# A change to a kernel

A Trainium2 kernel in raw Bass. Each change is traced through the code before it is run; then its result is given, and at the end why.

## The inputs

The reference program's inputs, by name, type and shape:

~~~text
L0_attn_x: float32 [1, 2048, 128]
L0_attn_ln_g: float32 [128]
L0_attn_ln_b: float32 [128]
L0_attn_w1_w: float32 [128, 128]
L0_attn_w1_b: float32 [128]
L0_attn_v1_w: float32 [128, 128]
L0_attn_v1_b: float32 [128]
L0_attn_w2_w: float32 [128, 128]
L0_attn_w2_b: float32 [128]
L0_attn_conv_w: float32 [128, 1, 3]
L0_attn_A_log: float32 [128, 16]
L0_attn_D_skip: float32 [128]
L0_attn_W_dt: float32 [128, 128]
L0_attn_b_dt: float32 [128]
L0_attn_W_B: float32 [128, 16]
L0_attn_W_C: float32 [128, 16]
L0_ffn_Wr: float32 [128, 8]
L0_ffn_br: float32 [8]
L0_ffn_W1: float32 [8, 128, 512]
L0_ffn_b1: float32 [8, 512]
L0_ffn_W2: float32 [8, 512, 128]
L0_ffn_b2: float32 [8, 128]
L0_c: float32 [1, 128]
L0_wmod: float32 [128, 768]
L1_attn_Wq: float32 [128, 128]
L1_attn_bq: float32 [128]
L1_attn_Wk: float32 [128, 128]
L1_attn_bk: float32 [128]
L1_attn_Wv: float32 [128, 128]
L1_attn_bv: float32 [128]
L1_attn_Wo: float32 [128, 128]
L1_attn_bo: float32 [128]
L1_ffn_router_w: float32 [8, 128]
L1_ffn_w1: float32 [8, 128, 512]
L1_ffn_w2: float32 [8, 512, 128]
L1_c: float32 [1, 128]
L1_wmod: float32 [128, 768]
~~~

## The kernel

This version passes the check below. Parts that the changes do not touch are left out, as marked.

~~~python
from contextlib import ExitStack
import numpy as np
import concourse.bass as bass
from concourse import mybir
F32 = mybir.dt.float32
BF16 = mybir.dt.bfloat16
ALU = mybir.AluOpType
ACT = mybir.ActivationFunctionType
AX = mybir.AxisListType
D = 128
L = 2048
C = 512
NC = L // C
TILES = L // 128
# ... lines 15 to 21 stand in the diff
COL = {n: i for i, n in enumerate(COLS)}
A_LOG = len(COLS)
NCOLS = A_LOG + NS
MATS = ["mean", "ident", "w1", "v1", "w2", "W_dt", "W_BC", "WqT", "WkT", "WvT", "WoT", "group", "rotate", "bv_rows"]
FIRST_MATS = 4
MAT = {n: i for i, n in enumerate(MATS)}
SA, CA, GA, SB, CB, GB = range(6)
# ... lines 29 to 34 left out
ROUNDS = 8
I32 = mybir.dt.int32
NH = 16
HD = D // NH
# ... lines 39 to 43 left out
SHIFT = 2
# ... lines 45 to 47 left out
PAIRED = 3 * HD
MAIN = 2 * PAIRED + 2 * HD
EXT = 64
# ... lines 51 to 53 left out
    for hf in range(2):
# ... lines 55 to 60 left out
RING = 3
# ... lines 62 to 64 left out
def entry(kt, hf, rows=True):
# ... lines 66 to 68 left out
def build(nc, xT_in, cols_in, mats_in, wmod_in, bcsel_in, router_in, digits_in, cos_in, sin_in, spread_in, moe_in, out):
    with ExitStack() as ctx:
# ... lines 71 to 75 left out
        def sem(name):
            return ctx.enter_context(nc.semaphore(name))
        psum = ctx.enter_context(nc.psum_tensor("psum", [128, 8, C], F32))
        def banks(b, n):
            return psum[:, b:b + n, :].rearrange("p b c -> p (b c)")
# ... lines 81 to 84 left out
        bcsel = sb("bcsel", [128, 2 * NS], BF16)
# ... lines 86 to 90 left out
        diag_skip = sb("diag_skip", [128, 128])
        eps_col = sb("eps_col", [128, 1])
        xT = sb("xT", [128, L])
        h0T = sb("h0T", [128, L])
# ... lines 95 to 102 left out
        def mat(name):
            return mats[:, MAT[name], :]
# ... lines 105 to 130 left out
        o_sb = sb("o_sb", [128, 2, C])
        sums = sb("sums", [128, SPAN])
        spread_sums = sb("spread_sums", [128, HD, 128])
        ssm_scope, ssm_sb = phase()
        x1pad = ssm_sb("x1pad", [128, L + 2])
        conv_a = ssm_sb("conv_a", [128, 2, C])
        conv_b = ssm_sb("conv_b", [128, 2, C])
        vT = ssm_sb("vT", [128, L])
        uT = ssm_sb("uT", [128, L])
        dt_x = ssm_sb("dt_x", [128, L])
        dt_z = ssm_sb("dt_z", [128, L])
        dt_w = ssm_sb("dt_w", [128, L])
        dt_ln = ssm_sb("dt_ln", [128, L])
        conv_y, bc_r1, dt_abs, dt_e, dt_r = h0T, normT, dt_z, dt_z, dt_ln
        dtT = ssm_sb("dtT", [128, L])
        dtuT = ssm_sb("dtuT", [128, L])
        bc_p1 = ssm_sb("bc_p1", [128, L], BF16)
        bc_p2 = ssm_sb("bc_p2", [128, L], BF16)
# ... lines 149 to 157 stand in the diff
        yvT = dt_x
        ssm_scope.close()
        moe_scope, moe_sb = phase()
        gate_eq = moe_sb("gate_eq", [128, L])
        gate_rank = moe_sb("gate_rank", [128, L])
        gate_valid = moe_sb("gate_valid", [128, L])
        gate_bc = moe_sb("gate_bc", [128, 2, L])
        hidden = moe_sb("hidden", [128, 2, HC, C])
        gated = moe_sb("gated", [128, 2, C])
        moe_acc = moe_sb("moe_acc", [128, L])
        early_out = moe_sb("early_out", [128, EARLY, L])
        moe_scope.close()
        attn_scope, attn_sb = phase()
        qkT = [attn_sb(n, [128, L]) for n in ("qT", "kT")]
        cosT = attn_sb("cosT", [128, L])
        sinT = attn_sb("sinT", [128, L])
        attn_scope.close()
        attn_scope, attn_sb = phase()
        probs = attn_sb("probs", [128, 4, L])
        qk_parts = [attn_sb(n, [128, 3, L], BF16) for n in ("q_parts", "k_parts")]
        rope_cos = attn_sb("rope_cos", [128, 2, C])
        rope_sin = attn_sb("rope_sin", [128, 2, C])
        qk_rest = attn_sb("qk_rest", [128, 2, C])
        q_stack = attn_sb("q_stack", [128, UN, 2, HALF], BF16)
        k_stack = attn_sb("k_stack", [128, UN, L], BF16)
        k_ext = [attn_sb("k_ext", [128, 2, L], BF16)[:],
                 ln_xc[:].bitcast(BF16).rearrange("p (u t) -> p u t", u=2)]
# ... lines 185 to 190 stand in the diff
        o_dram = nc.dram_tensor("o_dram", (128, NC, C), F32).ap()
        sums_dram = nc.dram_tensor("sums_dram", (NH, NC, C), F32).ap()
        params_in = sem("params_in")
        mats_loaded = sem("mats_loaded")
        x_in = [sem(f"x_in{c}") for c in range(NC)]
        wmod_loaded = sem("wmod_loaded")
# ... lines 197 to 225 left out
        dt_x_ready = sem("dt_x_ready")
        bc_p1_ready = sem("bc_p1_ready")
        bc_r1_ready = sem("bc_r1_ready")
        bc_p2_ready = sem("bc_p2_ready")
        bc_parts_ready = sem("bc_parts_ready")
        dt_abs_ready = sem("dt_abs_ready")
        dt_z_ready = sem("dt_z_ready")
        dt_w_ready = sem("dt_w_ready")
        dt_ln_ready = sem("dt_ln_ready")
        dt_e_ready = sem("dt_e_ready")
        dt_r_ready = sem("dt_r_ready")
        dt_ready = sem("dt_ready")
# ... lines 238 to 246 stand in the diff
        scan_done = sem("scan_done")
        carry_done = sem("carry_done")
        y_added = sem("y_added")
        yv_ready = sem("yv_ready")
        w2_ps = sem("w2_ps")
        w2_o_ready = sem("w2_o_ready")
# ... lines 253 to 274 left out
            m["gates_in"] = [sem(f"l{layer}_gates_in{k}") for k in range(2)]
            ms.append(m)
        block = ctx.enter_context(nc.Block())
        def ln_steps(first, count, *parts):
            for s in range(NC * first, NC * (first + count) + 3):
# ... lines 280 to 287 stand in the diff
            return t[:, hf * HALF:(hf + 1) * HALF]
        def side_rows(side):
            return slice(EXT * side, EXT * (side + 1))
        def load_q(eng, h, u):
            rows, stack = bass.ds(h * HD, HD), q_stack[:, u]
            for side in range(2):
                lo = EXT * side
                every = q_dram[rows, :, side].rearrange("i b f t -> (i b) (f t)")
                eng.dma_start(stack[lo:lo + 2 * PAIRED, 0, :], every.unsqueeze(0).to_broadcast([2, PAIRED, HALF])).then_inc(stack_in[u], 16)
                eng.dma_start(stack[lo + 2 * PAIRED:lo + MAIN, 0, :], q_dram[rows, 0:2, side].rearrange("i b f t -> i b (f t)")).then_inc(stack_in[u], 16)
                eng.dma_start(stack[lo + SHIFT:lo + SHIFT + HD, 1, :], q_dram[rows, 2, side].rearrange("i f t -> i (f t)")).then_inc(stack_in[u], 16)
        def load_k(eng, h, u):
            rows, stack, ext = bass.ds(h * HD, HD), k_stack[:, u, :], k_ext[u // 2][:, u % 2, :]
            for side in range(2):
                lo = EXT * side
                for a in range(3):
                    times = 3 if a < 2 else 2
                    at = lo + a * PAIRED
                    eng.dma_start(stack[at:at + times * HD], k_dram[rows, a, :].unsqueeze(1).to_broadcast([HD, times, L])).then_inc(stack_in[u], 16)
                eng.dma_start(ext[lo + SHIFT:lo + SHIFT + HD], k_dram[rows, 2, :]).then_inc(stack_in[u], 16)
        @block.sync
        def _(sp):
            sp.dma_start(cols[:], cols_in).then_inc(params_in, 16)
            sp.dma_start(mats[:, :FIRST_MATS], mats_in[:, :FIRST_MATS]).then_inc(params_in, 16)
            sp.dma_start(bcsel_f[:], bcsel_in).then_inc(params_in, 16)
            for c in range(NC):
                sp.dma_start(chunk(xT, c), chunk(xT_in, c)).then_inc(x_in[c], 16)
# ... lines 315 to 320 stand in the diff
                def weights(e, k):
                    at = bass.ds(e, 1)
                    sp.dma_start(w1s[:, k, :], w1_in[at].rearrange("o p f -> (o p) f")).then_inc(m["weights_in"][k], 16)
                    sp.dma_start(w2s[:, k, :, :], w2_in[at].rearrange("o p c d -> (o p) c d")).then_inc(m["weights_in"][k], 16)
                    if layer == 0:
                        b1_in, b2_in = moe_in[layer][2:]
                        sp.dma_start(b1s[:, k, :], b1_in[at].rearrange("o p c -> (o p) c")).then_inc(m["weights_in"][k], 16)
                        sp.dma_start(b2s[:, k, :], b2_in[at].rearrange("o p c -> (o p) c")).then_inc(m["weights_in"][k], 16)
                def gates(e, k):
                    sp.dma_start(gate_bc[:, k, :], gates_dram[layer][bass.ds(e, 1)].rearrange("o t -> (o t)").partition_broadcast(128)).then_inc(m["gates_in"][k], 16)
# ... lines 331 to 354 left out
            def attention():
# ... lines 356 to 359 left out
                for hf in range(2):
                    sp.wait_ge(lo_ready, 4 * hf + 4)
                    sp.wait_ge(mid_ready, 4 * hf + 4)
                    at = slice(hf * HALF, (hf + 1) * HALF)
                    for side in range(2):
                        c = 2 * hf + side
                        sp.dma_start(q_dram[:, :, side, hf, :], qk_parts[0][:, :, c * C:(c + 1) * C]).then_inc(parts_stored, 16)
                    sp.dma_start(k_dram[:, :, at], qk_parts[1][:, :, at]).then_inc(parts_stored, 16)
# ... lines 368 to 377 left out
                with sp.Fori(0, NH // UN - 1) as i:
                    for u in range(UN):
                        h = i * UN + u
                        sp.wait_ge(o_copied, h + 2)
                        store(u, sums_dram[bass.ds(h, 1)].rearrange("o j t -> (o j) t"), lambda j: o_dram[bass.ds(h * HD, HD), j, :])
# ... lines 383 to 385 left out
                for u in range(UN):
                    h = NH - UN + u
                    sp.wait_ge(o_copied, h + 2)
                    if u == 0:
                        for k in range(2):
                            sp.wait_ge(o_stored[k], 16 * STORES * (1 + h // 2))
                        sp.dma_start(sums[0:h * HD, :], sums_dram[0:h].rearrange("h j t -> (h j t)").rearrange("(p t) -> p t", t=SPAN)).then_inc(o_in, 16)
# ... lines 393 to 398 stand in the diff
            for c in range(NC):
                sp.wait_ge(ln_in_ready, 4 * NC + c + 1)
                sp.dma_start(chunk(out, c), chunk(xT, c)).then_inc(out_done, 16)
            sp.wait_ge(out_done, 16 * NC)
        @block.tensor
        def _(pe):
            mm = nc.tensor.matmul
            def modulation():
                pe.wait_ge(wmod_loaded, 16)
                pe.wait_ge(silu_c_ready, 1)
                for j in range(12):
                    i = mm(psum[:, 7, j:j + 1], wmod[:, j, :], silu_c[:, j // 6:j // 6 + 1],
                           start=True, stop=True)
                i.then_inc(mod_ps_ready, 1)
            def layer_norms(first, *sources):
                def mean(n):
# ... lines 415 to 419 left out
                    if k > first:
                        pe.wait_ge(ln_xc_ready, n - NC + 1)
                    mm(psum[:, c, :], mat("mean"), chunk(sources[k - first], c), start=True, stop=True).then_inc(ln_mean_ready, 1)
                    if n == 1:
                        modulation()
                def var(n):
# ... lines 426 to 429 left out
                    for t in range(TPC):
                        i = mm(psum[:, 4 + c, t:t + 1], ln_sq[:, c % 2, t * 128:(t + 1) * 128], mat("mean")[:, 0:1],
                               start=True, stop=True)
                    i.then_inc(ln_var_ready, 1)
                def spread_rstd(n):
                    c = n % NC
                    pe.wait_ge(ln_rstd_ready, n + 1)
                    for t in range(TPC):
                        i = mm(psum[:, 4 + c, t * 128:(t + 1) * 128],
                               ln_rstd[:, c % 2, t:t + 1].to_broadcast([128, 128]), mat("ident"), start=True, stop=True)
                    i.then_inc(ln_bc_ready, 1)
                ln_steps(first, len(sources), (var, 2), (spread_rstd, 3), (mean, 0))
            def ssm_inputs():
                for c in range(NC):
                    pe.wait_ge(normed_ready, c + 1)
                    mm(psum[:, c, :], mat("w1"), chunk(normT, c), start=True, stop=True).then_inc(x1_ps, 1)
                    mm(psum[:, 4 + c, :], mat("v1"), chunk(normT, c), start=True, stop=True).then_inc(v_ps, 1)
                pe.wait_ge(mats_loaded, 16)
                for c in range(NC):
                    pe.wait_ge(x1_ready, c + 1)
                    pe.wait_ge(v_ready, c + 1)
                    pe.wait_ge(u_ready, c + 1)
# ... lines 452 to 512 stand in the diff
                pe.wait_ge(router_loaded, 32)
                for t in range(TILES):
                    if t % TPC == 0:
                        pe.wait_ge(normed_ready, done + t // TPC + 1)
                    i = mm(psum[:, 4, t * NE:(t + 1) * NE], normT[:, t * 128:(t + 1) * 128], router_w[layer],
                           start=True, stop=True)
                i.then_inc(m["logits_ready"], 1)
            def spread_gates(layer):
                m = ms[layer]
                pe.wait_ge(m["wide_ready"], 1)
                for t in range(TILES):
                    i = mm(psum[:, 4 + t // TPC, (t % TPC) * 128:(t % TPC + 1) * 128],
                           ln_xc[:, t * 128:(t + 1) * 128], mat("ident"), start=True, stop=True)
                i.then_inc(m["rep_ps"], 1)
            def experts(layer):
                m = ms[layer]
                pe.sem_inc(m["out_ps"], 2)
                done = {"mms": 0, "rounds": ROUNDS}
                def between():
                    done["mms"] += 1
                    if done["mms"] % ROUND_MMS == 0 and done["rounds"] < ROUNDS:
                        pe.wait_ge(m["thr_step"], done["rounds"] * 6 + 3)
                        mm(psum[:, 6, 0:1], mat("group"), thr_f["keep"][:], start=True, stop=True).then_inc(m["thr_counted"], 1)
# ... lines 536 to 579 left out
            def attention_inputs():
                done = 2 * NC
                pe.wait_ge(ln_xn_ready, 4 * NC)
                def project(m):
                    c, j = m // 2, m % 2
                    pe.wait_ge(normed_ready, done + c + 1)
                    if m >= 2:
                        pe.wait_ge(qk_raw, m - 1)
                    mm(psum[:, 4 + j, :], mat(("WqT", "WkT")[j]), chunk(normT, c), start=True, stop=True).then_inc(qk_ps, 1)
                def rotate(m):
# ... lines 590 to 593 left out
                    mm(psum[:, 6 + j, :], mat("rotate"), chunk(qkT[j], c), start=True, stop=True).then_inc(rot_ps, 1)
# ... lines 595 to 602 left out
            def attention():
# ... lines 604 to 606 left out
                pe.sem_inc(pv_done, 4)
                def ring(hs, u, p):
                    bank = (u + p) % RING
# ... lines 610 to 615 left out
                def maxima(hs, u, p, turn=0):
# ... lines 617 to 619 left out
                    bank = ring(hs, u, p)
                    at = qt // 8 * C + qt % TPC * 128
                    mm(bank, q_stack[side_rows(side), u, 0, at:at + 128], k_stack[side_rows(side), u, c * C:(c + 1) * C],
                       start=True, stop=True).then_inc(s1_ps, 1)
                def row(hs, hf, g, slot):
# ... lines 625 to 631 left out
                def scores(u, kt, hf, slot, part, side):
                    k = (k_stack[:, u, :], k_ext[u // 2][:, u % 2, :])[part]
                    at = hf * C
# ... lines 635 to 680 left out
            def attention_out():
# ... lines 682 to 688 left out
                for c in range(NC):
                    pe.wait_ge(attn_ready, c + 1)
                    mm(psum[:, 4 + c, :], mat("WoT"), chunk(attnT, c), start=True, stop=True).then_inc(wo_ps, 1)
# ... lines 692 to 707 left out
        def _(act):
# ... lines 709 to 713 left out
            def layer_norms(first, *results):
                def square(n):
# ... lines 716 to 719 left out
                    f(ln_sq[:, c % 2, :], chunk(ln_xc, c), ACT.Square).then_inc(ln_sq_ready, 1)
# ... lines 721 to 728 left out
                def scaled(n):
                    c = n % NC
                    dst, scale, bias, ready = results[n // NC - first]
# ... lines 732 to 734 left out
                    f(chunk(dst, c), ln_xn[:, c % 2, :], ACT.Identity, scale=scale, bias=bias).then_inc(ready, 1)
                ln_steps(first, len(results), (square, 1), (std, 2), (scaled, 3))
            def ssm_inputs():
                for c in range(NC):
                    act.wait_ge(x1_ps, c + 1)
                    f(x1pad[:, 1 + c * C:1 + (c + 1) * C], psum[:, c, :], ACT.Identity,
                      bias=col("w1_b")).then_inc(x1_ready, 1)
                    act.wait_ge(v_ps, c + 1)
                    f(chunk(vT, c), psum[:, 4 + c, :], ACT.Silu, bias=col("v1_b")).then_inc(v_ready, 1)
                for c in range(NC):
                    act.wait_ge(conv_ready, c + 1)
                    f(chunk(uT, c), chunk(conv_y, c), ACT.Silu).then_inc(u_ready, 1)
                for hf in range(2):
                    act.wait_ge(dt_ps, 2 * hf + 2)
                    f(half(dt_abs, hf), banks(2 * hf, 2), ACT.Abs, bias=col("b_dt")).then_inc(dt_abs_ready, 1)
                    act.wait_ge(bc_ps, 2 * hf + 2)
                    f(half(bc_p1, hf), banks(4 + 2 * hf, 2), ACT.Identity).then_inc(bc_p1_ready, 1)
                f(expA[:], cols[:, A_LOG:A_LOG + NS], ACT.Exp).then_inc(expA_ready, 1)
                for hf in range(2):
                    act.wait_ge(dt_abs_ready, hf + 1)
                    f(half(dt_z, hf), half(dt_abs, hf), ACT.Exp, scale=-1.0).then_inc(dt_z_ready, 1)
                for hf in range(2):
                    act.wait_ge(dt_w_ready, hf + 1)
                    f(half(dt_ln, hf), half(dt_w, hf), ACT.Ln).then_inc(dt_ln_ready, 1)
# ... lines 759 to 775 stand in the diff
                    act.wait_ge(w2_ps, c + 1)
                    if c >= 2:
                        act.wait_ge(ln_in_ready, NC + c - 1)
                    f(proj_o[:, c % 2, :], psum[:, c, :], ACT.Identity, bias=gated_w2b[:],
                      scale=modc(0, GA)).then_inc(w2_o_ready, 1)
            def route(layer):
                m = ms[layer]
                act.wait_ge(m["route_step"], 3)
                f(rt["prob"][:], rt["logit"][:], ACT.Exp).then_inc(m["exp_ready"], 1)
            def experts(layer):
                m = ms[layer]
                act.sem_inc(m["hid_ready"], HC)
# ... lines 788 to 796 left out
                def keep(n):
                    k, tb = n // NC, n % NC
                    act.wait_ge(m["out_ps"], n + 3)
                    f(chunk(early_out[:, k, :], tb), psum[:, 4 + tb % 2, :], ACT.Identity, bias=b2s[:, k, :]).then_inc(early_copied, 1)
                for n in range(2 * NC):
                    hid(0, n // NC, n % NC)
                    if n == 1:
                        act.wait_ge(m["rep_ps"], 1)
                        f(gates_rep[:], banks(4, 4), ACT.Identity).then_inc(m["rep_ready"], 1)
# ... lines 806 to 814 left out
            def attention_inputs():
                def raw(m):
                    c, j = m // 2, m % 2
                    act.wait_ge(qk_ps, m + 1)
                    f(chunk(qkT[j], c), psum[:, 4 + j, :], ACT.Identity, bias=col(("bq", "bk")[j])).then_inc(qk_raw, 1)
                def hi(m):
                    c, j = m // 2, m % 2
                    act.wait_ge(roped, m + 1)
                    f(chunk(qk_parts[j][:, 0, :], c), chunk(qkT[j], c), ACT.Identity).then_inc(hi_ready, 1)
                def mid(m):
                    c, j = m // 2, m % 2
                    act.wait_ge(rest_ready, m + 1)
                    f(chunk(qk_parts[j][:, 1, :], c), qk_rest[:, m % 2, :], ACT.Identity).then_inc(mid_ready, 1)
# ... lines 828 to 836 left out
            def attention():
                act.sem_inc(p_ready, 2)
                act.sem_inc(o_copied, 1)
                for k in range(2):
                    act.sem_inc(o_stored[k], 16 * STORES)
# ... lines 842 to 844 left out
                def row(u, hf, g, slot):
                    act.wait_ge(s2_ps, g + 1)
                    for side in range(2):
                        at = slice(EXT * side, EXT * side + SHIFT)
                        i = f(q_stack[at, u, 1, hf * C:(hf + 1) * C], psum[at, 2 * slot + side, :], ACT.Identity)
                    i.then_inc(p_ready, 1)
                def exponentials(h, kt, hf, rows=True):
                    n = entry(kt, hf, rows)
                    slot = n % 2
# ... lines 854 to 856 left out
                    f(probs[:, kt % 4, hf * HALF:(hf + 1) * HALF], banks(2 * slot, 2), ACT.Exp, scale=SCALE).then_inc(p_ready, 1)
                def head(h, u, turn, following=True):
# ... lines 859 to 870 left out
                    f(o_sb[:, u % 2, :], psum[:, 7, :], ACT.Identity).then_inc(o_copied, 1)
# ... lines 872 to 880 left out
            def attention_out():
                for c in range(NC):
# ... lines 883 to 885 left out
                    f(proj_o[:, c % 2, :], psum[:, 4 + c, :], ACT.Identity, bias=gated_bo[:],
                      scale=modc(1, GA)).then_inc(wo_o_ready, 1)
            modulation()
            layer_norms(0, (h0T, modc(0, CA), modc(0, SA), ln_in_ready), (normT, col("ln_g"), col("ln_b"), normed_ready))
            ssm_inputs()
# ... lines 891 to 902 left out
        @block.gpsimd
        def _(pool):
            g = nc.gpsimd
            def ssm_inputs():
                for hf in range(2):
# ... lines 908 to 921 stand in the diff
                    pool.wait_ge(gated_sem, value)
                    pool.wait_ge(m["acc_done"], n + 2)
                    g.tensor_tensor(chunk(moe_acc, tb), chunk(moe_acc, tb), gated[:, tb % 2, :],
                                    ALU.add).then_inc(m["acc_done"], 1)
                if layer == 0:
                    pool.sem_inc(m["acc_done"], 2 + NC)
                    for n in range(NC, EARLY * NC):
                        add(n, n % NC, early_gated, n + 1)
                else:
                    pool.sem_inc(m["acc_done"], 1)
                    pool.wait_ge(ln_in_ready, 2 * NC * (layer + 1))
                    g.memset(moe_acc[:], 0.0).then_inc(m["acc_done"], 1)
                with pool.Fori(0 if layer else 1, NE // 2) as i:
                    for k in range(2):
                        for tb in range(NC):
                            n = i * 2 * NC + (k * NC + tb)
                            add(n, tb, m["out_gated"], n + 3)
            def attention_inputs():
                pool.wait_ge(ln_in_ready, 3 * NC)
                pool.wait_ge(tables_in, 48)
                for m in range(2 * NC):
# ... lines 943 to 946 left out
                    g.tensor_tensor(rope_cos[:, m % 2, :], chunk(qkT[j], c), chunk(cosT, c), ALU.mult).then_inc(cos_ready, 1)
# ... lines 948 to 961 left out
            def attention():
                pool.wait_ge(v_pad, 3)
                pool.wait_ge(v_all_ready, TILES)
                def head_values(h, u):
                    g.tensor_copy(v_head[:, u, :, 0:HD + 1], v_all[:, :, bass.ds(h, 1), :].rearrange("p k o d -> p k (o d)")).then_inc(v_head_ready, 1)
                def row_maxima(hs, hf):
# ... lines 968 to 972 left out
                    g.tensor_tensor(max_parts[:, tiles, 0:1], row_max[:, tiles, :], no_shift[:], ALU.add).then_inc(max_hi_ready, 1)
# ... lines 974 to 998 left out
        def _(dve):
            v = nc.vector
            def constants():
                v.memset(eps_col[:], EPS).then_inc(constants_ready, 1)
                v.memset(x1pad[:, 0:1], 0.0).then_inc(pad_ready, 1)
                v.memset(x1pad[:, L + 1:L + 2], 0.0).then_inc(pad_ready, 1)
                dve.wait_ge(params_in, 48)
                v.tensor_copy(ident_b[:], mat("ident")).then_inc(constants_ready, 1)
                v.tensor_copy(bcsel[:], bcsel_f[:]).then_inc(bcsel_ready, 1)
                v.tensor_scalar(diag_skip[:], mat("ident"), col("D_skip"), None, ALU.mult).then_inc(diag_ready, 1)
            def modulation():
# ... lines 1010 to 1015 left out
                v.tensor_scalar(scales, scales, 1.0, None, ALU.add).then_inc(mod_step, 1)
                v.tensor_scalar(sign, gates, 0.0, 2.0, ALU.is_ge, ALU.mult).then_inc(mod_step, 1)
                dve.wait_ge(mod_step, 3)
                v.tensor_scalar(sign, sign, -1.0, None, ALU.add).then_inc(mod_step, 1)
                dve.wait_ge(mod_step, 4)
                v.tensor_tensor(size, gates, sign, ALU.mult).then_inc(mod_step, 1)
                dve.wait_ge(mod_step, 5)
                v.scalar_tensor_tensor(gates, size, 0.25, sign, ALU.max, ALU.mult).then_inc(mod_step, 1)
                dve.wait_ge(mod_step, 6)
                v.tensor_tensor(gated_bo[:], col("bo"), modc(1, GA), ALU.mult).then_inc(mod_ready, 1)
                v.tensor_tensor(gated_w2b[:], col("w2_b"), modc(0, GA), ALU.mult).then_inc(mod_ready, 1)
            def layer_norms(first, *sources):
                def centre(n):
# ... lines 1029 to 1032 left out
                    v.tensor_tensor(chunk(ln_xc, c), chunk(sources[n // NC - first], c), psum[:, c, :], ALU.subtract).then_inc(ln_xc_ready, 1)
# ... lines 1034 to 1041 left out
                def normed(n):
# ... lines 1043 to 1048 left out
                    v.tensor_tensor(ln_xn[:, c % 2, :], chunk(ln_xc, c), psum[:, 4 + c, :], ALU.mult).then_inc(ln_xn_ready, 1)
                ln_steps(first, len(sources), (normed, 3), (centre, 0), (rstd, 2))
            def ssm_inputs():
                dve.wait_ge(pad_ready, 2)
                for c in range(NC):
                    s, at = c % 2, c * C
                    dve.wait_ge(x1_ready, min(c + 2, NC))
                    v.tensor_scalar(conv_a[:, s, :], x1pad[:, at:at + C], col("conv0"), None, ALU.mult).then_inc(conv_step, 1)
                    dve.wait_ge(conv_step, 2 * c + 1)
                    v.scalar_tensor_tensor(conv_b[:, s, :], x1pad[:, at + 1:at + 1 + C], col("conv1"), conv_a[:, s, :],
                                           ALU.mult, ALU.add).then_inc(conv_step, 1)
                    dve.wait_ge(conv_step, 2 * c + 2)
                    v.scalar_tensor_tensor(chunk(conv_y, c), x1pad[:, at + 2:at + 2 + C], col("conv2"), conv_b[:, s, :],
                                           ALU.mult, ALU.add).then_inc(conv_ready, 1)
                for hf in range(2):
                    dve.wait_ge(bc_p1_ready, hf + 1)
                    v.scalar_tensor_tensor(half(bc_r1, hf), half(bc_p1, hf), col("part1"), banks(4 + 2 * hf, 2),
                                           ALU.mult, ALU.add).then_inc(bc_r1_ready, 1)
                dve.wait_ge(expA_ready, 1)
                v.tensor_scalar(negA[:], expA[:], -1.0, None, ALU.mult).then_inc(negA_ready, 1)
                for hf in range(2):
                    dve.wait_ge(dt_z_ready, hf + 1)
                    v.tensor_scalar(half(dt_w, hf), half(dt_z, hf), 1.0, None, ALU.add).then_inc(dt_w_ready, 1)
                for hf in range(2):
                    dve.wait_ge(dt_w_ready, hf + 1)
                    v.scalar_tensor_tensor(half(dt_e, hf), half(dt_w, hf), 1.0, half(dt_z, hf),
                                           ALU.subtract, ALU.subtract).then_inc(dt_e_ready, 1)
                for hf in range(2):
                    dve.wait_ge(bc_p2_ready, hf + 1)
                    dve.wait_ge(bc_r1_ready, hf + 1)
                    v.scalar_tensor_tensor(half(bc_parts, hf), half(bc_p2, hf), col("part2"), half(bc_r1, hf),
                                           ALU.mult, ALU.add).then_inc(bc_parts_ready, 1)
                    dve.wait_ge(dt_e_ready, hf + 1)
                    dve.wait_ge(dt_ln_ready, hf + 1)
                    v.tensor_tensor(half(dt_r, hf), half(dt_ln, hf), half(dt_e, hf), ALU.subtract).then_inc(dt_r_ready, 1)
                    dve.wait_ge(dt_r_ready, hf + 1)
                    dve.wait_ge(dt_x_ready, hf + 1)
                    v.tensor_tensor(half(dtT, hf), half(dt_x, hf), half(dt_r, hf), ALU.add).then_inc(dt_ready, 1)
# ... lines 1087 to 1117 stand in the diff
                    v.tensor_tensor(chunk(xT, c), chunk(xT, c), proj_o[:, c % 2, :], ALU.add).then_inc(ln_in_ready, 1)
            def route(layer):
                m = ms[layer]
                steps = [0]
                def step(i):
                    steps[0] += 1
                    i.then_inc(m["route_step"], 1)
                    dve.wait_ge(m["route_step"], steps[0])
                def wide(t):
                    return t[:].unsqueeze(2).to_broadcast([128, TILES, NE])
                def each(t):
                    return t.unsqueeze(1).to_broadcast([128, TILES, NE])
                logits = psum[:, 4, 0:TILES * NE].rearrange("p (t e) -> p t e", e=NE)
                dve.wait_ge(m["logits_ready"], 1)
                if layer == 0:
                    step(v.tensor_tensor(rt["logit"][:], logits, each(router_b), ALU.add))
# ... lines 1134 to 1138 left out
                step(v.tensor_reduce(rs["sum"][:], rt["prob"][:], AX.X, ALU.add))
# ... lines 1140 to 1151 left out
                step(v.tensor_tensor(rt["gate"][:], rt["best1"][:], rt["prob"][:], ALU.mult))
# ... lines 1153 to 1155 left out
                    step(v.tensor_tensor(rt["gate"][:], rt["gate"][:], wide(rs["inv"]), ALU.mult))
                v.tensor_copy(gate_wide, rt["gate"][:].unsqueeze(3).to_broadcast([128, TILES, NE, REP])).then_inc(m["wide_ready"], 1)
            def keep_capacity():
# ... lines 1159 to 1161 left out
                with dve.Fori(0, ROUNDS) as r:
                    at = bass.ds(r, 1)
                    dve.wait_ge(m["thr_step"], r * 6 + 1)
                    v.tensor_tensor(thr["try"][:], thr["low"][:], digits[:, at], ALU.bitwise_or).then_inc(m["thr_step"], 1)
                    dve.wait_ge(m["thr_step"], r * 6 + 2)
                    v.tensor_scalar(gate_eq[:], gates_rep[:], thr["try"][:].bitcast(F32), None, ALU.is_ge,
                                    ALU.add, accum_out=thr_f["count"][:]).then_inc(thr_count_done, 1)
                    dve.wait_ge(thr_count_done, r + 1)
                    v.tensor_scalar(thr_f["keep"][:], thr_f["count"][:], CAP - 0.5, None, ALU.is_ge).then_inc(m["thr_step"], 1)
                    dve.wait_ge(m["thr_counted"], r + 1)
                    v.tensor_scalar(thr["add"][:], psum[:, 6, 0:1], -1.0, digit_size[:, at], ALU.add, ALU.mult).then_inc(m["thr_step"], 1)
                    dve.wait_ge(m["thr_step"], r * 6 + 4)
                    v.tensor_tensor(thr["low"][:], thr["low"][:], thr["add"][:], ALU.bitwise_or).then_inc(m["thr_step"], 3)
# ... lines 1175 to 1187 left out
                v.tensor_tensor(gate_valid[:], gates_rep[:], gate_eq[:], ALU.mult).then_inc(m["gates_final"], 1)
            def experts(layer):
                m = ms[layer]
                dve.sem_inc(m["out_gated"], 2 if layer else 2 + EARLY * NC)
                if layer == 0:
                    for n in range(EARLY * NC):
# ... lines 1194 to 1198 left out
                        if k == 0:
                            v.tensor_tensor(chunk(moe_acc, tb), o, g, ALU.mult).then_inc(early_gated, 1)
                        else:
                            dve.wait_ge(m["acc_done"], n + 1)
                            v.tensor_tensor(gated[:, tb % 2, :], o, g, ALU.mult).then_inc(early_gated, 1)
# ... lines 1204 to 1216 left out
                for c in range(NC):
                    dve.wait_ge(m["acc_done"], 2 + NE * NC - (NC - 1 - c))
                    v.scalar_tensor_tensor(chunk(xT, c), chunk(moe_acc, c), modc(layer, GB), chunk(xT, c),
                                           ALU.mult, ALU.add).then_inc(ln_in_ready, 1)
            def attention_inputs():
                dve.wait_ge(tables_in, 48)
                def rope(m):
                    c, j = m // 2, m % 2
                    dve.wait_ge(rot_ps, m + 1)
                    v.tensor_tensor(rope_sin[:, m % 2, :], psum[:, 6 + j, :], chunk(sinT, c), ALU.mult).then_inc(sin_ready, 1)
                    dve.wait_ge(sin_ready, m + 1)
                    dve.wait_ge(cos_ready, m + 1)
                    v.tensor_tensor(chunk(qkT[j], c), rope_cos[:, m % 2, :], rope_sin[:, m % 2, :], ALU.add).then_inc(roped, 1)
                def rest(m):
# ... lines 1231 to 1235 left out
                    v.tensor_tensor(qk_rest[:, m % 2, :], chunk(qkT[j], c), chunk(qk_parts[j][:, 0, :], c), ALU.subtract).then_inc(rest_ready, 1)
                def low(m):
# ... lines 1238 to 1240 left out
                    v.tensor_tensor(chunk(qk_parts[j][:, 2, :], c), qk_rest[:, m % 2, :], chunk(qk_parts[j][:, 1, :], c), ALU.subtract).then_inc(lo_ready, 1)
# ... lines 1242 to 1251 left out
                for t in range(TILES):
                    dve.wait_ge(av_ps, TPC * (t // TPC) + TPC)
                    src = psum[:, t // TPC, (t % TPC) * 128:(t % TPC + 1) * 128].rearrange("p (h d) -> p h d", h=NH)
                    v.tensor_tensor(v_all[:, t, :, 0:HD], src, bv, ALU.add).then_inc(v_all_ready, 1)
            def attention():
                dve.sem_inc(s1_read, SN)
                dve.sem_inc(max_parts_ready, 2)
# ... lines 1259 to 1263 left out
                def head(hs, u):
                    for p in range(SN):
                        qt, c, _ = MAXIMA[p]
                        bank = 4 + (u + p) % RING
                        dve.wait_ge(s1_ps, hs * SN + (p + 1))
                        v.tensor_reduce(tile_max[:, qt, c:c + 1], psum[:, bank, :], AX.X, ALU.max).then_inc(s1_read, 1)
# ... lines 1270 to 1272 left out
                with dve.Fori(0, NH // UN) as i:
                    for u in range(UN):
                        head(i * UN + u, u)
                dve.wait_ge(o_in, 32)
                for k in range(2):
                    dve.wait_ge(o_stored[k], 16 * STORES * (1 + NH // 2))
                v.reciprocal(sums[:], sums[:]).then_inc(inv_ready, 1)
                for c in range(NC):
# ... lines 1281 to 1287 stand in the diff
            residual(w2_o_ready)
            layer_norms(2, xT)
            route(0)
            keep_capacity()
            experts(0)
# ... lines 1293 to 1299 left out
def kernel(**inputs):
# ... lines 1301 to 1303 left out
    ident = np.eye(128, dtype=np.float32)
# ... lines 1305 to 1331 left out
    bcsel = ((p % 32 == np.arange(32)[None, :]) & (p < 96)).astype(np.float32)
    spread = ((p[:, :, None] % HD == np.arange(HD)[None, :, None]) & (p[:, :, None] // HD == np.arange(128) // HD)).astype(np.float32)
# ... lines 1334 to 1357 left out
~~~

## The check

Each version is built for the chip and then run in the instruction-level simulator with its race detector on. The run must end, and the outputs must be finite and agree with the reference within bounds. A version can fail by a data race, a semaphore race, a deadlock, NaN or inf, wrong values, a read of memory that it has not written, or a refusal by the build. The simulator fills memory that was never written with NaN and refuses most reads of bytes that still belong to an earlier tile.

## Change 1, to the kernel above

~~~diff
--- before.py
+++ after.py
@@ -15,7 +15,8 @@
 TPC = C // 128
 HALF = L // 2
 NS = 16
-UNS = 4
+B_RING = 4
+DA_BANK, C_BANK, Y_BANK = 0, 4, 6
 EPS = 1e-5
 COLS = ["ln_g", "ln_b", "w1_b", "v1_b", "w2_b", "b_dt", "D_skip", "conv0", "conv1", "conv2",
         "c0", "c1", "bq", "bk", "bo", "part1", "part2"]
@@ -149,9 +150,8 @@
         bc_parts = ssm_sb("bc_parts", [128, L], BF16)
         expA = ssm_sb("expA", [128, NS])
         negA = ssm_sb("negA", [128, NS])
-        ssm_dA = ssm_sb("ssm_dA", [128, 2, HALF])
-        ssm_b = dt_z[:].rearrange("p (k t) -> p k t", k=2)
-        ssm_dBu = dt_ln[:].rearrange("p (k t) -> p k t", k=2)
+        ssm_b = ssm_sb("ssm_b", [128, B_RING, HALF])
+        ssm_dBu = h0T[:].rearrange("p (k t) -> p k t", k=2)
         ssm_h = ssm_sb("ssm_h", [128, 2, HALF])
         ssm_g = ssm_sb("ssm_g", [128, 2, HALF])
         ssm_carry = ssm_sb("ssm_carry", [128, NS])
@@ -185,6 +185,7 @@
         v_all = attn_sb("v_all", [128, KT, NH, HD + 1])
         v_head = attn_sb("v_head", [128, UN, KT, VM])
         attn_scope.close()
+        b_dram = nc.dram_tensor("b_dram", (NS, L), F32).ap()
         attnT = h0T
         q_dram = nc.dram_tensor("q_dram", (128, 3, 2, 2, C), BF16).ap()
         k_dram = nc.dram_tensor("k_dram", (128, 3, L), BF16).ap()
@@ -238,9 +239,9 @@
         dtu_ready = sem("dtu_ready")
         expA_ready = sem("expA_ready")
         negA_ready = sem("negA_ready")
-        b_bc_ready = sem("b_bc_ready")
+        b_stored = sem("b_stored")
+        b_in = [sem(f"b_in{k}") for k in range(B_RING)]
         c_bc_ready = sem("c_bc_ready")
-        b_copied = sem("b_copied")
         dBu_ready = sem("dBu_ready")
         g_ready = sem("g_ready")
         dA_ready = sem("dA_ready")
@@ -280,8 +281,6 @@
                 for part, behind in parts:
                     if NC * first <= s - behind < NC * (first + count):
                         part(s - behind)
-        def c_bank(hf, k):
-            return 2 if k == 0 else (6, 4)[hf]
         def chunk(t, c):
             return t[:, c * C:(c + 1) * C]
         def half(t, hf):
@@ -315,6 +314,15 @@
             sp.dma_start(mats[:, FIRST_MATS:], mats_in[:, FIRST_MATS:]).then_inc(mats_loaded, 16)
             sp.dma_start(router[:], router_in).then_inc(router_loaded, 16)
             sp.dma_start(digits[:], digits_in).then_inc(router_loaded, 16)
+            def ssm_inputs():
+                sp.wait_ge(bc_r1_ready, 2)
+                sp.dma_start(b_dram, bc_r1[0:NS, :]).then_inc(b_stored, 16)
+                sp.wait_ge(b_stored, 16)
+                for n in range(2 * NS):
+                    if n >= B_RING:
+                        sp.wait_ge(dBu_ready, n - B_RING + 1)
+                    row = b_dram[n % NS, n // NS * HALF:(n // NS + 1) * HALF]
+                    sp.dma_start(ssm_b[:, n % B_RING, :], row.partition_broadcast(128)).then_inc(b_in[n % B_RING], 16)
             def moe(layer):
                 m = ms[layer]
                 w1_in, w2_in = moe_in[layer][:2]
@@ -393,6 +401,7 @@
                         sp.dma_start(attnT[0:h * HD, :], o_dram[0:h * HD].rearrange("r j t -> r (j t)")).then_inc(o_in, 16)
                     at = slice(h * HD, (h + 1) * HD)
                     store(u, sums[at, :], lambda j: attnT[at, j * C:(j + 1) * C])
+            ssm_inputs()
             moe(0)
             attention()
             moe(1)
@@ -452,61 +461,43 @@
                     mm(psum[:, c, :], mat("W_dt"), chunk(uT, c), start=True, stop=True).then_inc(dt_ps, 1)
                     mm(psum[:, 4 + c, :], mat("W_BC"), chunk(uT, c), start=True, stop=True).then_inc(bc_ps, 1)
             def ssm_scan():
-                def spread(bank, hf, column, done):
+                def skip(hf):
+                    if hf:
+                        pe.wait_ge(yv_ready, hf)
+                    for j in range(2):
+                        mm(psum[:, Y_BANK + j, :], diag_skip[:], chunk(uT, 2 * hf + j),
+                           start=True, stop=False, skip_group_check=True)
+                def spread_c(n):
+                    hf, k = n // NS, n % NS
+                    if n:
+                        pe.wait_ge(g_ready, n)
                     for j in range(2):
                         at = hf * HALF + j * C
-                        i = mm(psum[:, bank + j, :], bcsel[:, bass.ds(column, 1)].to_broadcast([128, 128]),
+                        i = mm(psum[:, C_BANK + j, :], bcsel[:, NS + k:NS + k + 1].to_broadcast([128, 128]),
                                bc_parts[:, at:at + C], start=True, stop=True)
-                    i.then_inc(done, 1)
-                def spread_b(hf, n, column):
-                    pe.wait_ge(b_copied, n)
-                    spread(0, hf, column, b_bc_ready)
-                def spread_c(hf, n, k, column):
+                    i.then_inc(c_bc_ready, 1)
+                def add_y(n):
                     pe.wait_ge(g_ready, n + 1)
-                    spread(c_bank(hf, k), hf, column + NS, c_bc_ready)
-                def add_y(hf, n, slot, last):
-                    pe.wait_ge(g_ready, n + 3)
                     for j in range(2):
-                        i = mm(psum[:, 4 + 2 * hf + j, :], mat("ident"), ssm_g[:, slot, j * C:(j + 1) * C],
-                               start=False, stop=last, skip_group_check=True)
+                        i = mm(psum[:, Y_BANK + j, :], mat("ident"), ssm_g[:, n % 2, j * C:(j + 1) * C],
+                               start=False, stop=n % NS == NS - 1, skip_group_check=True)
                     i.then_inc(y_added, 1)
-                def state(hf, i, k, first=False, last=False):
-                    n = i * UNS + (hf * NS + k)
-                    column = i * UNS + k
-                    spread_c(hf, n, k % 2, column)
-                    if not last or k < UNS - 2:
-                        spread_b(hf, n + 2, column + 2)
-                    elif hf == 0:
-                        spread_b(1, n + 2, k + 2 - UNS)
-                    if not first:
-                        add_y(hf, n - 1, (k + 1) % 2, False)
-                    if last and k == UNS - 1:
-                        add_y(hf, n, k % 2, True)
                 pe.wait_ge(bc_parts_ready, 2)
-                pe.wait_ge(dt_x_ready, 2)
-                pe.wait_ge(dt_abs_ready, 2)
                 pe.wait_ge(bcsel_ready, 1)
                 pe.wait_ge(diag_ready, 1)
-                spread(0, 0, 0, b_bc_ready)
-                spread_b(0, 1, 1)
-                for hf in range(2):
-                    for j in range(2):
-                        mm(psum[:, 4 + 2 * hf + j, :], diag_skip[:], chunk(uT, 2 * hf + j),
-                           start=True, stop=False, skip_group_check=True)
-                    for k in range(UNS):
-                        if hf and k == 1:
-                            pe.wait_ge(yv_ready, 1)
-                        state(hf, 0, k, first=k == 0)
-                    with pe.Fori(1, NS // UNS - 1) as i:
-                        for k in range(UNS):
-                            state(hf, i, k)
-                    for k in range(UNS):
-                        state(hf, NS // UNS - 1, k, last=True)
+                spread_c(0)
+                skip(0)
+                for n in range(2 * NS):
+                    if n + 1 < 2 * NS:
+                        spread_c(n + 1)
+                    add_y(n)
+                    if n == NS - 1:
+                        skip(1)
             def ssm_out():
                 for c in range(NC):
                     pe.wait_ge(yv_ready, c // 2 + 1)
                     if c == 0:
-                        pe.wait_ge(g_ready, 2 * NS + 2)
+                        pe.wait_ge(g_ready, 2 * NS)
                     mm(psum[:, c, :], mat("w2"), chunk(yvT, c), start=True, stop=True).then_inc(w2_ps, 1)
             def route(layer, done):
                 m = ms[layer]
@@ -759,17 +750,21 @@
                     f(half(dt_x, hf), banks(2 * hf, 2), ACT.Relu, bias=col("b_dt")).then_inc(dt_x_ready, 1)
             def ssm_scan():
                 act.wait_ge(negA_ready, 1)
-                for hf in range(2):
-                    act.wait_ge(dt_ready, hf + 1)
-                    with act.Fori(0, NS // UNS) as i:
-                        for k in range(UNS):
-                            n = i * UNS + (hf * NS + k)
-                            act.wait_ge(b_bc_ready, n + 1)
-                            act.wait_ge(dBu_ready, n + 1)
-                            f(ssm_b[:, k % 2, :], banks(0, 2), ACT.Identity).then_inc(b_copied, 1)
-                            act.wait_ge(scan_done, n + 1)
-                            f(ssm_dA[:, k % 2, :], half(dtT, hf), ACT.Exp,
-                              scale=negA[:, bass.ds(i * UNS + k, 1)]).then_inc(dA_ready, 1)
+                act.wait_ge(dt_x_ready, 2)
+                def decay(n):
+                    hf, k = n // NS, n % NS
+                    if k == 0:
+                        act.wait_ge(dt_ready, hf + 1)
+                    f(banks(DA_BANK + 2 * (n % 2), 2), half(dtT, hf), ACT.Exp, scale=negA[:, k:k + 1]).then_inc(dA_ready, 1)
+                def keep(n):
+                    f(ssm_carry[:, n:n + 1], ssm_h[:, n % 2, HALF - 1:HALF], ACT.Identity).then_inc(carry_done, 1)
+                for n in range(2 * NS + 2):
+                    if n >= 2:
+                        act.wait_ge(scan_done, n - 1)
+                    if n < 2 * NS:
+                        decay(n)
+                    if 2 <= n < NS + 2:
+                        keep(n - 2)
             def ssm_out():
                 act.wait_ge(mod_ready, 2)
                 for c in range(NC):
@@ -908,14 +903,14 @@
                     pool.wait_ge(bc_r1_ready, hf + 1)
                     g.tensor_copy(half(bc_p2, hf), half(bc_r1, hf)).then_inc(bc_p2_ready, 1)
             def ssm_scan():
-                for hf in range(2):
-                    pool.wait_ge(dtu_ready, hf + 1)
-                    with pool.Fori(0, NS // UNS) as i:
-                        for k in range(UNS):
-                            n = i * UNS + (hf * NS + k)
-                            pool.wait_ge(b_copied, n + 1)
-                            pool.wait_ge(scan_done, n + 1)
-                            g.tensor_tensor(ssm_dBu[:, k % 2, :], half(dtuT, hf), ssm_b[:, k % 2, :], ALU.mult).then_inc(dBu_ready, 1)
+                for n in range(2 * NS):
+                    hf = n // NS
+                    if n % NS == 0:
+                        pool.wait_ge(dtu_ready, hf + 1)
+                    pool.wait_ge(b_in[n % B_RING], 16 * (n // B_RING + 1))
+                    if n >= 2:
+                        pool.wait_ge(scan_done, n - 1)
+                    g.tensor_tensor(ssm_dBu[:, n % 2, :], half(dtuT, hf), ssm_b[:, n % B_RING, :], ALU.mult).then_inc(dBu_ready, 1)
             def experts(layer):
                 m = ms[layer]
                 def add(n, tb, gated_sem, value):
@@ -1087,31 +1082,33 @@
                     dve.wait_ge(dt_ready, hf + 1)
                     v.tensor_tensor(half(dtuT, hf), half(dtT, hf), half(uT, hf), ALU.mult).then_inc(dtu_ready, 1)
             def ssm_scan():
-                dve.wait_ge(dtu_ready, 2)
-                dve.sem_inc(dBu_ready, 2)
-                dve.sem_inc(g_ready, 2)
-                dve.sem_inc(scan_done, 2)
-                dve.sem_inc(carry_done, 2)
-                for hf in range(2):
-                    with dve.Fori(0, NS // UNS) as i:
-                        for k in range(UNS):
-                            n = i * UNS + (hf * NS + k)
-                            at = bass.ds(i * UNS + k, 1)
-                            s = k % 2
-                            dve.wait_ge(dBu_ready, n + 3)
-                            dve.wait_ge(dA_ready, n + 1)
-                            dve.wait_ge(g_ready, n + 1)
-                            dve.wait_ge(carry_done, n + 1)
-                            v.tensor_tensor_scan(ssm_h[:, s, :], ssm_dA[:, s, :], ssm_dBu[:, s, :],
-                                                 ssm_carry[:, at] if hf else 0.0,
-                                                 ALU.mult, ALU.add).then_inc(scan_done, 1)
-                            dve.wait_ge(c_bc_ready, n + 1)
-                            dve.wait_ge(scan_done, n + 3)
-                            dve.wait_ge(y_added, n + 1)
-                            v.tensor_tensor(ssm_g[:, s, :], ssm_h[:, s, :], banks(c_bank(hf, s), 2), ALU.mult).then_inc(g_ready, 1)
-                            v.tensor_copy(ssm_carry[:, at], ssm_h[:, s, HALF - 1:HALF]).then_inc(carry_done, 1)
-                    dve.wait_ge(y_added, 2 + NS * (hf + 1))
-                    v.tensor_tensor(half(yvT, hf), banks(4 + 2 * hf, 2), half(vT, hf), ALU.mult).then_inc(yv_ready, 1)
+                def scan(n):
+                    hf, k = n // NS, n % NS
+                    dve.wait_ge(dBu_ready, n + 1)
+                    dve.wait_ge(dA_ready, n + 1)
+                    if n >= 2:
+                        dve.wait_ge(g_ready, n - 1)
+                        dve.wait_ge(carry_done, min(n - 1, NS))
+                    v.tensor_tensor_scan(ssm_h[:, n % 2, :], banks(DA_BANK + 2 * (n % 2), 2), ssm_dBu[:, n % 2, :],
+                                         ssm_carry[:, k:k + 1] if hf else 0.0,
+                                         ALU.mult, ALU.add).then_inc(scan_done, 1)
+                def weigh(n):
+                    dve.wait_ge(c_bc_ready, n + 1)
+                    dve.wait_ge(scan_done, n + 1)
+                    if n >= 2:
+                        dve.wait_ge(y_added, n - 1)
+                    v.tensor_tensor(ssm_g[:, n % 2, :], ssm_h[:, n % 2, :], banks(C_BANK, 2), ALU.mult).then_inc(g_ready, 1)
+                def gate(hf):
+                    dve.wait_ge(y_added, NS * (hf + 1))
+                    v.tensor_tensor(half(yvT, hf), banks(Y_BANK, 2), half(vT, hf), ALU.mult).then_inc(yv_ready, 1)
+                scan(0)
+                for n in range(2 * NS):
+                    if n + 1 < 2 * NS:
+                        scan(n + 1)
+                    if n == NS:
+                        gate(0)
+                    weigh(n)
+                gate(1)
             def residual(ready):
                 for c in range(NC):
                     dve.wait_ge(ready, c + 1)
@@ -1281,7 +1278,6 @@
                     dve.wait_ge(inv_ps, c + 1)
                     v.tensor_tensor(chunk(attnT, c), chunk(attnT, c), psum[:, c, :], ALU.mult).then_inc(attn_ready, 1)
             constants()
-            dve.sem_inc(y_added, 2)
             layer_norms(0, xT, h0T)
             ssm_inputs()
             ssm_scan()
~~~

### Trace

1. Hunks in order.
- Constants: `UNS` goes; `B_RING = 4` and `DA_BANK, C_BANK, Y_BANK = 0, 4, 6` come.
- SBUF: `ssm_dA` goes, `ssm_b` becomes its own four-slot tensor, and `ssm_dBu` moves from `dt_ln` to `h0T`.
- DRAM: `b_dram`, (16, 2048) F32.
- Semaphores: `b_bc_ready` and `b_copied` go; `b_stored` and four `b_in` come. `c_bank` goes.
- SP: `ssm_inputs` stores `bc_r1[0:NS, :]` and broadcasts rows, before `moe(0)`.
- PE: C spreads in banks 4 and 5, Y in 6 and 7, no B spreads; `ssm_out` waits `g_ready` 32 instead of 34.
- ACT: `decay` writes PSUM banks 0-3; `keep` writes `ssm_carry`.
- Pool: unrolled, fed by `b_in`.
- DVE: `scan`, `weigh`, `gate`; all the initial `sem_inc` lines go, including the late `dve.sem_inc(y_added, 2)`.

2. Space. `ssm_b` costs 4*1024*4 = 16384 bytes and `ssm_dA` returned 8192. The ssm phase is now 8200 + 8192 (convs) + 49152 (six [128, L] F32) + 16384 + 12288 (three BF16) + 128 + 16384 + 16384 + 64 = 127176 bytes. The second attention phase, with `UN` = 4 and `KT` = 16 inferred, is 32768 + 24576 + 12288 + 16384 + 16384 + 8192 + 9216 = 119808 plus `v_head`, 256 bytes per unit of `VM`. `VM` and `phase()` are left out. `VM` of 32 would make attention the larger phase. The total cannot be formed from the printed lines, and nothing printed shows an overflow.

3. Does `bc_r1[0:16]` hold the plain B rows? `bcsel` sums partitions p, p+32 and p+64 below 96, so `W_BC` yields three copies of 32 rows. `bc_r1` is `bc_p1 * part1 + psum`. For a high, middle and low split, the first group takes factor 0, leaving rows 0-15 as B in fp32; column `NS + k` is C, consistent with this. The values of `part1` are left out, so this rests on the natural order of the split.

4. SP ring. `sp.wait_ge(bc_r1_ready, 2)` covers both halves; `sp.wait_ge(b_stored, 16)` separates the DRAM write from its reads, which the Trainium skill's DMA page requires because queue order alone does not.
- Trips 0-3 fill slots 0-3. Trip 4 waits `dBu_ready` 1, so slot 0 has been read. Trip 17 goes to slot 1 after `dBu_ready` 14, that is trip 13, also slot 1. Trip 31 waits 28.
- Pool waits `16 * (n // B_RING + 1)`: 16 at n = 0, 80 at 17, 128 at 31. Trip n of a slot is issued only after Pool consumed n-4, which waited for its full count. So one DMA is in flight per `b_in`, and no partial counts mix.
- `row` is a one-dimensional 1024-element AP with `partition_broadcast(128)`, the form that `gates` uses after its rearrange.

5. Is `h0T` free when Pool writes `ssm_dBu`? `conv_y` is `h0T`, last read by ACT for `uT`. Pool's trip 1 writes chunks 2 and 3 after only `dtu_ready` 1. That comes from `dt_ready` 1, which needs `dt_x_ready` 1. On ACT the first `dt_x` follows the second `dt_z`, gated by `dt_abs_ready` 2, which needs `dt_ps` 4, and PE issued that after `u_ready` 4. All four `conv_y` reads are therefore complete, by semaphores. Slot reuse: trip n waits `scan_done` n-1, so scan n-2 has read the slot.

6. Are banks 0-3 free for `decay`? Their contents were the dt projections, read by ACT for `dt_abs` and `dt_x`. `act.wait_ge(dt_x_ready, 2)` closes the last read, and `dt_abs_ready` 2 was awaited earlier. PE no longer touches these banks in the scan, so its dropped `dt_x_ready` and `dt_abs_ready` waits have nothing left to guard. `decay(n)` waits `scan_done` n-1: trip 2 rewrites banks 0 and 1 after scan 0; trip 31 rewrites 2 and 3 after scan 29. The concurrent scan of the other parity reads the other pair, so the collision rule on the PSUM page is met.

7. Operand legality. ScalarE writes PSUM in F32, a 4-byte dtype. `tensor_tensor_scan` takes one PSUM tensor (`banks(DA_BANK...)`), one SBUF tensor and an SBUF column. `weigh` also takes one of each. The PSUM page allows VectorE at most one PSUM tensor input, and both comply. All start at partition 0.

8. Banks 4-7. They held the `W_BC` results. `bc_parts_ready` 2 follows `bc_r1_ready` 2, hence every read by ACT and DVE, before `spread_c(0)` and `skip(0)`. `spread_c(n)` waits `g_ready` n, so weigh n-1 has read banks 4 and 5. `skip` opens each Y bank with one `start=True`; every `add_y` uses `start=False`, and the C matmuls live in other banks, so no written bits of Y are cleared inside a group.

9. The DVE and PE order, by hand.
- scan 0 needs dBu 1 and dA 1. scan 1 needs 2 and 2; `decay(1)` waits nothing from the scan. weigh 0 needs `c_bc_ready` 1. PE then passes `spread_c(1)` and `add_y(0)`.
- scan 2 needs `g_ready` 1 and `carry_done` 1; ACT trip 2 waits `scan_done` 1, does `decay(2)`, then `keep(0)`. It proceeds.
- weigh 2 needs `y_added` 1, and PE reaches `add_y(0)` after weigh 0. Fine.
- scan 16, before weigh 15, needs `g_ready` 15 and `carry_done` 15; `keep(14)` runs on ACT trip 16 after `scan_done` 15. scan 17 needs `carry_done` 16 from `keep(15)` on trip 17, after `scan_done` 16. No cycle.

10. The half boundary. Could `gate(0)` and `skip(1)` wait on each other? PE at n = 15 does `spread_c(16)` (`g_ready` 16), `add_y(15)`, then `skip(1)` waiting `yv_ready` 1. DVE at n = 16 does scan 17, then `gate(0)` waiting `y_added` 16, already due from `add_y(15)`. It increments `yv_ready`, then weigh 16 uses `c_bc_ready` 17, issued before `skip(1)`. The chain runs one way, and Y is read before it is reopened.

11. `ssm_h` and the carry. scan n overwrites slot n%2 after `g_ready` n-1 and `carry_done` `min(n - 1, NS)`. At n = 18 there is no `keep(16)`, and the minimum stays 16, matching sixteen increments. scan 16+k reads column k, written by `keep(k)`: k = 0 has count 15, k = 15 has 16. weigh waits `scan_done` n+1 even on its own engine, and `ssm_g` is rewritten only after `y_added` n-1.

12. The end. `gate(1)` waits `y_added` 32. `ssm_out` overwrites banks 0-3 after `g_ready` 32; weigh 31 waited `scan_done` 32, so the dA reads are done. `yvT` is `dt_x`, whose readers ended with `dt_ready` 2, which gates dtuT. The next `normT` write follows the whole scan, hence the `b_dram` store.

13. Removed increments. Every printed wait on `dBu_ready`, `g_ready`, `scan_done`, `carry_done` and `y_added` now counts from zero, and each has its increments from one engine. Three semaphores are added net; the total is not printed. SP delays `moe(0)` prefetches, but no printed scan instruction waits on those.

14. Weighing. No race, cycle or illegal operand appears. The riskiest new access is ACT writing dA into PSUM banks that DVE scans, closed by `act.wait_ge(scan_done, n - 1)` and the parity of the banks. What remains open is SBUF space and the hidden `part1` layout. The forecast is a pass.

Verdict before the run: it passes the check (chance of passing: 86 in 100).

### Result

The version passed the check.

## Why change 1 passed

A near version failed with a data race:

~~~text
RaceCondition: Single-core race (core 0)
WRITE(dt_ln) without proper synchronization with prior op WRITE(dt_ln) which is DVE instruction #63, but this WRITE is only synchronized with DVE instructions through #61.
Prior Instruction I-9010 : DVE TensorTensor wait:S[dt_ln_ready]>=2 out=[dt.float32@dt_ln_set+1024:[[2048, 128], [1, 1024]]] in=[dt.float32@dt_ln_set+1024:[[2048, 128], [1, 1024]], dt.float32@dt_z_set+1024:[[2048, 128], [1, 1024]]] op=AluOpType.subtract  update:S[dt_r_ready]++1
[cut]
~~~

From that version to this one:

~~~diff
--- before.py
+++ after.py
@@ -152,5 +152,5 @@
         negA = ssm_sb("negA", [128, NS])
         ssm_b = ssm_sb("ssm_b", [128, B_RING, HALF])
-        ssm_dBu = dt_ln[:].rearrange("p (k t) -> p k t", k=2)
+        ssm_dBu = h0T[:].rearrange("p (k t) -> p k t", k=2)
         ssm_h = ssm_sb("ssm_h", [128, 2, HALF])
         ssm_g = ssm_sb("ssm_g", [128, 2, HALF])
~~~

The place most likely to break is the second slot of `ssm_dBu`. Pool waits only `dtu_ready` 1 before trips 0 to 15, and trip 1 has no `scan_done` wait, so after trip 0 it writes elements 1024 to 2047 as soon as `b_in[1]` reaches 16. DVE works half by half in one loop: `dtuT` of half 0 comes before `bc_parts`, `dt_r`, `dtT` and `dtuT` of half 1.

In the near version `ssm_dBu` lay in `dt_ln`, and `dt_r` is `dt_ln`. The message fits: I-9010, DVE #63, writes `dt_ln_set+1024`, while the later write is ordered only through #61, which is the `dtuT` of half 0. The other writer is likely Pool's trip 1; the shown text does not name it.

`ssm_dBu = h0T[:].rearrange("p (k t) -> p k t", k=2)` moves the slots to bytes whose last reader, ACT forming `uT` from `conv_y`, finished earlier. `dtu_ready` 1 needs the first `dt_x`, which follows both `dt_z`, `dt_ps` 4 and `u_ready` 4.

The kernel before change 1, which passes, also kept `ssm_dBu` in `dt_ln`. There Pool waited `scan_done` first, and DVE gave its first two counts only after `dve.wait_ge(dtu_ready, 2)`. The deciding rule, from code and message: a semaphore value covers only work before its increment.

The trace in hindsight. The forecast was right. Step 5 decided it: it took Pool's trip 1 with only `dtu_ready` 1 and followed the chain to `u_ready` 4, which is the reason `h0T` is safe where `dt_ln` is not. Step 14 named the PSUM `decay` banks as the riskiest access, whereas the near version broke on the `ssm_dBu` slots. The recount agrees, including 127176 bytes, the ring waits 14 and 28, and `carry_done` 16. Step 2 rested on the left-out `VM` and `phase()`, and step 3 on left-out `part1` values; the pass settles both doubts for the build and the simulator. A chip run is not run.

To carry over. When a change drops the initial increments that held back an engine and loops over halves, check a buffer with two slots against a semaphore count that covers only one half: the second slot may lie over bytes the other half is still writing.
